# A change to a kernel

A Trainium2 kernel in raw Bass for eight cores. Each change is traced through the code before it is run; then its result is given, and at the end why.

## The inputs

From the reference program:

~~~python
kernel_name = 'mk_adj_resnorm_d1_adj_r2_348090'
_drawn_inputs = setup_inputs
def setup_inputs(seed: int=0):
    np.random.seed(seed)
    _w = jnp.asarray
    def _rec_inputs():
        import jax
        import jax.numpy as jnp
        _gk = jax.random.key(seed)
        x = -9.806e-05 + 1 * jax.random.normal(jax.random.fold_in(_gk, 1), (8192, 128), jnp.float32)
        _w = (1.0 + jnp.arange(8192, dtype=jnp.float32)) ** (-0.5)
        _w = _w / _w.mean()
        _pij = jnp.clip(0.00195312 * _w[:, None] * _w[None, :], 0.0, 1.0)
        _a = jax.random.uniform(jax.random.fold_in(_gk, 2), (8192, 8192)) < _pij
        _a = jnp.logical_or(_a, jnp.eye(8192, dtype=bool))
        _af = _a.astype(jnp.float32)
        adj = _af
        return (x, adj)
    x, adj = _rec_inputs()
    def _L0_gnn_setup():
        import jax, jax.numpy as jnp
        import numpy as np
        N, F_IN, HEADS, F_OUT = (2048, 128, 4, 32)
        DENSITY = 0.05
        key = jax.random.key(seed)
        k_x, k_adj, k_w, k_as, k_ad, k_b = jax.random.split(key, 6)
        x = jax.random.normal(k_x, (N, F_IN), dtype=jnp.float32)
        adj = (jax.random.uniform(k_adj, (N, N)) < DENSITY).astype(jnp.float32)
        adj = jnp.maximum(adj, jnp.eye(N, dtype=jnp.float32))
        weight = jax.random.normal(k_w, (HEADS * F_OUT, F_IN), dtype=jnp.float32) * 0.1
        att_src = jax.random.normal(k_as, (1, HEADS, F_OUT), dtype=jnp.float32) * 0.1
        att_dst = jax.random.normal(k_ad, (1, HEADS, F_OUT), dtype=jnp.float32) * 0.1
        bias = jax.random.normal(k_b, (HEADS * F_OUT,), dtype=jnp.float32) * 0.1
        return {'x': x, 'adj_matrix': adj, 'weight': weight, 'att_src': att_src, 'att_dst': att_dst, 'bias': bias}
    _L0_gnn_all = _L0_gnn_setup()
    _L0_gnn_in = {k: v for k, v in _L0_gnn_all.items() if k in ('weight', 'att_src', 'att_dst', 'bias')}
    del _L0_gnn_all
    return {'x': x, 'adj': adj, 'L0_gnn_weight': _L0_gnn_in['weight'], 'L0_gnn_att_src': _L0_gnn_in['att_src'], 'L0_gnn_att_dst': _L0_gnn_in['att_dst'], 'L0_gnn_bias': _L0_gnn_in['bias']}
def setup_inputs(seed=0):
    import zlib
    import numpy as np
    out = dict(_drawn_inputs(seed))
    spreads = {}
    factors = {}
    for name, (base, spread) in spreads.items():
        noise = np.random.default_rng([zlib.crc32(name.encode()), seed]).standard_normal(out[name].shape)
        drawn = base * np.exp(spread * noise) if base else spread * noise
        out[name] = jnp.asarray(drawn.astype(out[name].dtype))
    for name, factor in factors.items():
        out[name] = (out[name] * factor).astype(out[name].dtype)
    return out
~~~

## The kernel

This version passes the check below.

~~~python
from contextlib import ExitStack
import numpy as np
import concourse.bass as bass
from concourse import mybir
ALU = mybir.AluOpType
ACT = mybir.ActivationFunctionType
AX = mybir.AxisListType
F32 = mybir.dt.float32
F16 = mybir.dt.float16
BF16 = mybir.dt.bfloat16
F8 = mybir.dt.float8e4
P = 128
NCORES = 8
ADJ8 = 1.875
STEEP = 2.0 ** 30
FEATURE_SCALE = 2.0 ** 15
LEAK = 0.2
EPS = 1e-5
RING = 8
ROUND = 2
CHUNK = 8
PIECE = 8
VALS = 3
EARLY_STEPS = 4
HIGH_LAG = 1
LOW_LAG = 2
PART = 2
LAST_BY_TILE = 6
CUT = 2.0 ** -6
GROUPS = ((0, 1), (1, 2), (2, 4), (4, 8))
PE_ORDER = "p0 d0 d1 d2 d3 s0 s1 s2 s3 s4 p1 s5 s6 s7 p2 p3 t p4 b p5 p6 p7".split()
ACT_ORDER = "S p0 d0 d1 d2 d3 c0 p1 c1 p2 c2 p3 E e0 p4 p5 e1 h0 p6 h1 p7 q e2 h2 e3 S c3 h3".split()
DVE_ORDER = ("l0 l1 l2 t0 l3 f0 f1 l4 f2 f3 l5 l6 c0 l7 c1 c2 a f4 k0 b t1 f5 g f6 t2 w0 r1 m0 m1 w1 r2 m2 x0 t3 r3 x1 x2 "
             "w2 c3 m3 w3 k1 x3 f7").split()
ROW_HEADS = (3, 2, 1, 0)
EARLY_ROUNDS = 2
BY_POOL = (2, 3)
ACT_HEADS = (2, 2, 2, 2, 3, 2, 2, 2)
FIRST_HEADS = (2, 2, 1, 2, 2, 2, 2, 1)
def gat_resnorm(nc, xT, x_own, adj, w_nat_in, w_t_in, att_src, att_dst, bias, out):
    K, N = xT.shape
    ND = x_own.shape[0]
    HEADS, FO = att_src.shape[1], att_src.shape[2]
    HF = HEADS * FO
    EXT = HF + 2 * HEADS
    NT, DT = N // P, ND // P
    NR, NCH, NPIECE = NT // ROUND, NT // CHUNK, 2 * NT // PIECE
    V = FO + 1
    HALF = 2 * V
    SPAN = 2 * HALF
    ALONE = HEADS * HALF
    SUMS = ALONE + HEADS * V
    BANK = 512
    PER_BANK = BANK // EXT
    NH = ND // BANK
    NPART = DT // PART
    assert K == P and HF == P and ND == CHUNK * P and HEADS == 4 and SUMS <= BANK and DT == 8
    assert NCH == 8 and HEADS * NT <= 256 and EXT <= 136
    assert RING == NCH and NT % RING == 0 and RING % ROUND == 0 and LAST_BY_TILE <= RING
    with ExitStack() as ctx:
        def sb(name, shape, dt=F32):
            return ctx.enter_context(nc.sbuf_tensor(name, shape, dt))
        def sem(name):
            return ctx.enter_context(nc.semaphore(name))
        ps = ctx.enter_context(nc.psum_tensor("ps", [P, DT, BANK], F32))
        feat = sb("feat", [P, NT, HEADS, SPAN], F16)
        adj_f = sb("adj_f", [P, RING, ND])
        masks = sb("masks", [P, RING, ND])
        hs = sb("hs", [P, NT, EXT])
        d_rows = sb("d_rows", [P, HEADS, ND])
        val = sb("val", [P, VALS, PIECE * HF])
        s_all = sb("s_all", [P, NT, HEADS])
        wgt = sb("wgt", [P, 2, NT, HEADS])
        wgt_n = sb("wgt_n", [P, 2, NT, HEADS])
        w_s16 = sb("w_s16", [P, HEADS], BF16)
        w_abs = sb("w_abs", [P, HF + HEADS])
        x_max = sb("x_max", [P, NCH])
        size_w = sb("size_w", [P, HEADS])
        slack_w = sb("slack_w", [P, HEADS])
        ref_s = sb("ref_s", [P, HEADS])
        d_rel = sb("d_rel", [P, DT, HEADS])
        q_own = sb("q_own", [P, DT, HEADS])
        part_max = sb("part_max", [P, HEADS + 1])
        row_max = sb("row_max", [HEADS + 1, 1])
        diag_max = sb("diag_max", [HEADS + 1, HEADS + 1])
        glob = sb("glob", [P, HEADS + 1])
        head_size = sb("head_size", [P, HEADS])
        inv_size = sb("inv_size", [P, HEADS])
        ident = sb("ident", [P, P])
        ones = sb("ones", [P, P])
        head_mask = sb("head_mask", [P, HEADS])
        w_nat = sb("w_nat", [P, K])
        att = sb("att", [P, 2])
        att_cols = sb("att_cols", [P, 8])
        w_ext = sb("w_ext", [P, EXT])
        w_rep = sb("w_rep", [P, HEADS, P])
        xb = sb("xb", [P, DT, HF])
        bias_rows = sb("bias_rows", [P, HF])
        inv_den = sb("inv_den", [P, DT, HEADS])
        stats = sb("stats", [P, DT, 6])
        mean_var = sb("mean_var", [P, DT, 2])
        var_eps = sb("var_eps", [P, DT])
        rstd = sb("rstd", [P, DT])
        minus_half = sb("minus_half", [P, DT])
        x_cols = adj_f
        x16 = adj_f[:, :, :].bitcast(BF16).rearrange("p c (n k) -> p c n k", k=2)[:, :, :, 1]
        h_of = hs[:, :, 0:HF].rearrange("p t (h f) -> p t h f", h=HEADS)
        s_of = hs[:, :, HF:HF + HEADS]
        d_of = hs[:, 0:DT, HF + HEADS:EXT]
        wgt_s = w_rep[:, :, :].rearrange("p h (a b) -> p (h a b)", a=1).rearrange("p (k t h) -> p k t h", k=2, h=HEADS)
        hs_flat = hs[:, :, :].rearrange("p t k -> p (t k)")
        sums = hs_flat[:, 0:DT * SUMS].rearrange("p (t v) -> p t v", t=DT)
        by_head = sums[:, :, 0:ALONE].rearrange("p t (h q v) -> p t h q v", h=HEADS, q=2)
        tail = sums[:, :, ALONE:SUMS].rearrange("p t (h v) -> p t h v", h=HEADS)
        y = hs_flat[:, DT * SUMS:DT * (SUMS + HF)].rearrange("p (t k) -> p t k", t=DT)
        main = hs_flat[:, DT * (SUMS + HF):DT * (SUMS + HF + HEADS * V)].rearrange("p (t h v) -> p t h v", t=DT, h=HEADS)
        m_f8 = masks[:, :, :].bitcast(F8).rearrange("p r (n h) -> p r n h", h=4)
        a_f8 = adj_f[:, :, :].bitcast(F8).rearrange("p r (n h) -> p r n h", h=4)
        by_level = feat[:, :, :, :].rearrange("p t h (l k v) -> p t l k h v", l=2, k=2)
        by_kind = feat[:, :, :, :].rearrange("p t h (l k v) -> p l k t h v", l=2, k=2)
        rough = ps[:, 7, 0:HEADS * NT]
        att_psum = ps[:, 7, 0:2 * HEADS]
        w_sums = ps[:, 6, 0:HF + HEADS]
        max_rows = ps[0:HEADS + 1, 6, 0:P]
        max_all = ps[:, 6, P:P + HEADS + 1]
        w_in = sem("w_in")
        att_in = sem("att_in")
        x_in = [sem(f"x_in{c}") for c in range(NCH)]
        own_in = sem("own_in")
        consts = sem("consts")
        w_psum = sem("w_psum")
        w_ready = sem("w_ready")
        att_ready = sem("att_ready")
        rel_ready = sem("rel_ready")
        d_rel_ready = sem("d_rel_ready")
        q_ready = sem("q_ready")
        proj_psum = sem("proj_psum")
        hs_copied = sem("hs_copied")
        d_psum = sem("d_psum")
        d_copied = sem("d_copied")
        x_maxed = sem("x_maxed")
        rough_psum = sem("rough_psum")
        s_ready = sem("s_ready")
        prep = sem("prep")
        max_psum = sem("max_psum")
        exps = sem("exps")
        wgt_ready = sem("wgt_ready")
        val_ready = sem("val_ready")
        high_done = sem("high_done")
        rest_done = sem("rest_done")
        den_done = sem("den_done")
        den_step = sem("den_step")
        den_by_pool = sem("den_by_pool")
        adj_in = [sem(f"adj_in{r}") for r in range(RING // ROUND)]
        cmp_s = sem("cmp_s")
        cmp_v = sem("cmp_v")
        masks_ready = sem("masks_ready")
        tile_used = sem("tile_used")
        sums_done = sem("sums_done")
        sums_out = sem("sums_out")
        epi = sem("epi")
        xb_ready = sem("xb_ready")
        mv_ready = sem("mv_ready")
        rstd_step = sem("rstd_step")
        norm_done = sem("norm_done")
        stored = sem("stored")
        def group_of(jt):
            return next(g for g, (first, end) in enumerate(GROUPS) if first * CHUNK <= jt < end * CHUNK)
        def act_heads(i):
            return FIRST_HEADS[i] if i < len(FIRST_HEADS) else ACT_HEADS[i % len(ACT_HEADS)]
        def by_scalar(i):
            return sum(act_heads(j) > 0 for j in range(i + 1))
        def rows_needed(h):
            return (ROW_HEADS.index(h) + 1) * NH
        def part(k):
            return slice(k * PART, (k + 1) * PART)
        def piece(n):
            return slice(n // 2 * PIECE, (n // 2 + 1) * PIECE), n % 2, val[:, n % VALS, :].rearrange(
                "p (t h f) -> p t h f", t=PIECE, h=HEADS)
        def columns(tiles, level, kind):
            first = level * HALF + kind * V
            return feat[:, tiles, :, first:first + FO]
        def pieces_at(i):
            n = i // 4 + 2
            return (n,) if i >= 8 and i % 4 == 0 and n < NPIECE else ()
        block = ctx.enter_context(nc.Block())
        @block.sync
        def _(sp):
            sp.dma_start(w_nat[:, :], w_nat_in).then_inc(w_in, 16)
            sp.dma_start(w_ext[:, 0:HF], w_t_in).then_inc(w_in, 16)
            for c in range(NCH):
                sp.dma_start(x_cols[:, c, :], xT[:, c * CHUNK * P:(c + 1) * CHUNK * P]).then_inc(x_in[c], 16)
            for r in range(NR):
                slot = r * ROUND % RING
                if r < RING // ROUND:
                    sp.wait_ge(proj_psum, (r + 1) * ROUND)
                    sp.wait_ge(x_maxed, (r + 1) * ROUND)
                    sp.wait_ge(rough_psum, (r + 1) * ROUND)
                    if r == 0:
                        sp.wait_ge(d_psum, HEADS * NH)
                else:
                    sp.wait_ge(tile_used, (r + 1) * ROUND - RING)
                sp.dma_start(adj_f[:, slot:slot + ROUND, :],
                             adj[r * ROUND * P:(r + 1) * ROUND * P, :].rearrange("(j p) n -> p j n", p=P)
                             ).then_inc(adj_in[slot // ROUND], 16)
                if r == RING // ROUND - 1:
                    sp.dma_start(xb[:, :, :], x_own.rearrange("(t p) k -> p t k", p=P)).then_inc(own_in, 16)
                    sp.dma_start(bias_rows[:, :], bias.rearrange("(a n) -> a n", a=1).to_broadcast([P, HF])).then_inc(own_in, 16)
            for k in range(NPART):
                sp.wait_ge(norm_done, k + 1)
                sp.dma_start(out[k * PART * P:(k + 1) * PART * P, :].rearrange("(t p) k -> p t k", p=P),
                             y[:, part(k), :]).then_inc(stored, 16)
            sp.wait_ge(stored, 16 * NPART)
        @block.gpsimd
        def _(gp):
            gp.memset(ident[:, :], 0.0).then_inc(consts, 1)
            gp.memset(head_mask[:, :], 0.0).then_inc(consts, 1)
            gp.memset(ones[:, :], 1.0).then_inc(consts, 1)
            gp.memset(minus_half[:, :], -0.5).then_inc(consts, 1)
            gp.wait_ge(consts, 4)
            gp.affine_select(out=head_mask[:, :], in_=head_mask[:, :], compare_op=ALU.is_gt, fill=1.0,
                             base=0, pattern=[[FO, HEADS]], channel_multiplier=-1).then_inc(consts, 1)
            gp.affine_select(out=ident[:, :], in_=ident[:, :], compare_op=ALU.not_equal, fill=1.0,
                             base=0, pattern=[[-1, P]], channel_multiplier=1).then_inc(consts, 1)
            gp.wait_ge(consts, 6)
            gp.affine_select(out=head_mask[:, :], in_=head_mask[:, :], compare_op=ALU.is_gt, fill=0.0,
                             base=FO, pattern=[[FO, HEADS]], channel_multiplier=-1).then_inc(consts, 1)
            for k, g in enumerate(BY_POOL):
                tiles = slice(GROUPS[g][0] * CHUNK, GROUPS[g][1] * CHUNK)
                last = by_kind[:, :, :, tiles, :, FO]
                gp.wait_ge(exps, g + 1)
                for kind in range(2):
                    op = gp.tensor_scalar(wgt_s[:, kind, tiles, :], wgt[:, kind, tiles, :], FEATURE_SCALE, 1.0, ALU.mult, ALU.mult)
                op.then_inc(den_step, 1)
                gp.wait_ge(den_step, 2 * k + 1)
                for kind in range(2):
                    op = gp.tensor_copy(last[:, 0, kind, :, :], wgt_s[:, kind, tiles, :])
                op.then_inc(den_step, 1)
                gp.wait_ge(den_step, 2 * k + 2)
                for kind in range(2):
                    op = gp.tensor_tensor(last[:, 1, kind, :, :], wgt_s[:, kind, tiles, :], last[:, 0, kind, :, :], ALU.subtract)
                op.then_inc(den_by_pool, 1)
            gp.wait_ge(masks_ready, NR)
            gp.wait_ge(own_in, 32)
            gp.tensor_tensor(xb[:, :, :], xb[:, :, :],
                             bias_rows[:, :].rearrange("p (a n) -> p a n", a=1).to_broadcast([P, DT, HF]),
                             ALU.add).then_inc(xb_ready, 1)
            for k in range(NPART):
                gp.wait_ge(mv_ready, k + 1)
                gp.tensor_scalar(var_eps[:, part(k)], mean_var[:, part(k), 1], EPS, 1.0, ALU.add, ALU.mult).then_inc(rstd_step, 1)
                gp.wait_ge(rstd_step, 2 * k + 1)
                gp.tensor_tensor(rstd[:, part(k)], var_eps[:, part(k)], minus_half[:, part(k)], ALU.pow).then_inc(rstd_step, 1)
        @block.tensor
        def _(pe):
            pe.wait_ge(w_in, 32)
            pe.wait_ge(att_ready, 1)
            pe.matmul(att_psum, w_nat[:, :], att_cols[:, :], start=True, stop=True).then_inc(w_psum, 1)
            pe.wait_ge(w_ready, 3)
            pe.matmul(w_sums, ones[:, :], w_abs[:, :], start=True, stop=True).then_inc(w_psum, 1)
            def rough_terms(c):
                pe.wait_ge(x_in[c], 16)
                if c == 0:
                    pe.wait_ge(w_ready, 4)
                for t in range(CHUNK):
                    place = (c * CHUNK + t) * HEADS
                    mm = pe.matmul(rough[:, place:place + HEADS], x16[:, c, t * P:(t + 1) * P], w_s16[:, :],
                                   start=True, stop=True)
                mm.then_inc(rough_psum, 1)
            def project(c):
                pe.wait_ge(x_in[c], 16)
                if c == 1:
                    pe.wait_ge(d_copied, HEADS * NH)
                if c >= 2:
                    pe.wait_ge(hs_copied, c - 1)
                for t in range(CHUNK):
                    bank, place = 3 * (c % 2) + t // PER_BANK, t % PER_BANK * EXT
                    mm = pe.matmul(ps[:, bank, place:place + EXT], x_cols[:, c, t * P:(t + 1) * P], w_ext[:, :],
                                   start=True, stop=True)
                mm.then_inc(proj_psum, 1)
            def destination_rows(k):
                if k == 0:
                    pe.wait_ge(w_ready, 4)
                for half in range(NH):
                    n = k * NH + half
                    if n >= 3:
                        pe.wait_ge(d_copied, n - 2)
                    pe.matmul(ps[:, 3 + n % 3, :], w_rep[:, ROW_HEADS[k], :], x_cols[:, 0, half * BANK:(half + 1) * BANK],
                              start=True, stop=True).then_inc(d_psum, 1)
            def turn_largest(_):
                pe.wait_ge(prep, 2)
                pe.transpose(max_rows, part_max[:, :], ident[:, :]).then_inc(max_psum, 1)
            def spread_largest(_):
                pe.wait_ge(prep, 4)
                pe.matmul(max_all, ones[0:HEADS + 1, :], diag_max[:, :], start=True, stop=True).then_inc(max_psum, 1)
            for what in PE_ORDER:
                {"s": rough_terms, "p": project, "d": destination_rows, "t": turn_largest, "b": spread_largest}[what[0]](
                    int(what[1:] or 0))
            def products(jt, t):
                slot, nodes = jt % RING, slice(t * P, (t + 1) * P)
                for h in range(HEADS):
                    for level in range(2):
                        pe.matmul(ps[:, t, h * HALF:(h + 1) * HALF], m_f8[:, slot, nodes, h],
                                  feat[:, jt, h, level * HALF:(level + 1) * HALF],
                                  start=jt == 0 and h == 0 and level == 0, stop=False, skip_group_check=True)
                for level in range(2):
                    mm = pe.matmul(ps[:, t, ALONE:SUMS], a_f8[:, slot, nodes, 3], by_level[:, jt, level, 1, :, :],
                                   start=False, stop=jt == NT - 1 and level == 1, skip_group_check=True)
                if jt == NT - 1:
                    mm.then_inc(sums_done, 1)
                elif t == DT - 1:
                    mm.then_inc(tile_used, 1)
            def tile_ready(jt):
                if jt % ROUND == 0:
                    pe.wait_ge(masks_ready, jt // ROUND + 1)
                if jt % PIECE == 0:
                    pe.wait_ge(rest_done, 2 * (jt // PIECE) + 2)
                    for g, (first, _) in enumerate(GROUPS):
                        if jt == first * CHUNK:
                            if g in BY_POOL:
                                pe.wait_ge(den_by_pool, BY_POOL.index(g) + 1)
                            else:
                                pe.wait_ge(den_done, 2 * (g + 1))
            pe.wait_ge(hs_copied, NCH)
            pe.wait_ge(prep, 5)
            for jt in range(NT - LAST_BY_TILE):
                tile_ready(jt)
                for t in range(DT):
                    products(jt, t)
            for t in range(DT):
                for jt in range(NT - LAST_BY_TILE, NT):
                    if t == 0:
                        tile_ready(jt)
                    products(jt, t)
        @block.scalar
        def _(act):
            with nc.allow_non_contiguous_dma(reason="two columns of 128 values"):
                act.dma_start(att[:, 0:1], att_src.rearrange("a h (f o) -> (a h f) o", o=1)).then_inc(att_in, 16)
                act.dma_start(att[:, 1:2], att_dst.rearrange("a h (f o) -> (a h f) o", o=1)).then_inc(att_in, 16)
            def compare(i):
                if i >= RING:
                    act.wait_ge(tile_used, i - RING + 1)
                act.wait_ge(s_ready, group_of(i) + 1)
                if i == 0:
                    act.wait_ge(d_copied, HEADS * NH)
                for h in range(act_heads(i)):
                    op = act.activation(m_f8[:, i % RING, :, h], d_rows[:, h, :], ACT.Sigmoid,
                                        bias=s_all[:, i, h:h + 1], saturate=False)
                op.then_inc(cmp_s, 1)
            def high(n):
                tiles, kind, v = piece(n)
                act.wait_ge(val_ready, n + 1)
                act.activation(columns(tiles, 0, kind), v, ACT.Copy).then_inc(high_done, 1)
            def copy_projected(c):
                act.wait_ge(proj_psum, c + 1)
                for b, first in enumerate(range(0, CHUNK, PER_BANK)):
                    n = min(PER_BANK, CHUNK - first)
                    op = act.activation(hs[:, c * CHUNK + first:c * CHUNK + first + n, :],
                                        ps[:, 3 * (c % 2) + b, 0:n * EXT].rearrange("p (t k) -> p t k", t=n), ACT.Copy)
                op.then_inc(hs_copied, 1)
            def copy_row(k):
                for half in range(NH):
                    n = k * NH + half
                    act.wait_ge(d_psum, n + 1)
                    act.activation(d_rows[:, ROW_HEADS[k], half * BANK:(half + 1) * BANK], ps[:, 3 + n % 3, :],
                                   ACT.Copy).then_inc(d_copied, 1)
            def exponentials(g):
                tiles = slice(GROUPS[g][0] * CHUNK, GROUPS[g][1] * CHUNK)
                act.wait_ge(rel_ready, g + 1)
                act.activation(wgt[:, 0, tiles, :], s_of[:, tiles, :], ACT.Exp, scale=1.0 / STEEP)
                act.activation(wgt[:, 1, tiles, :], s_of[:, tiles, :], ACT.Exp, scale=LEAK / STEEP).then_inc(exps, 1)
            def own_exponentials(_):
                act.wait_ge(d_rel_ready, 1)
                act.activation(q_own[:, :, :], d_rel[:, :, :], ACT.Exp, scale=(1.0 - LEAK) / STEEP).then_inc(q_ready, 1)
            def load_table(func):
                return lambda _: act.preload_act_table(func)
            for what in ACT_ORDER:
                {"S": load_table(ACT.Sigmoid), "E": load_table(ACT.Exp), "p": copy_projected, "d": copy_row,
                 "e": exponentials, "q": own_exponentials, "h": high, "c": compare}[what[0]](int(what[1:] or 0))
            for i in range(EARLY_STEPS, NT):
                compare(i)
                for n in pieces_at(i - HIGH_LAG):
                    high(n)
            for k in range(NPART):
                act.wait_ge(sums_done, (k + 1) * PART)
                act.activation(sums[:, part(k), :], ps[:, part(k), 0:SUMS], ACT.Copy).then_inc(sums_out, 1)
        @block.vector
        def _(dve):
            dve.wait_ge(att_in, 32)
            dve.wait_ge(consts, 7)
            dve.tensor_scalar(att_cols[:, 0:HEADS], head_mask[:, :], att[:, 0:1], STEEP, ALU.mult, ALU.mult)
            dve.tensor_scalar(att_cols[:, HEADS:8], head_mask[:, :], att[:, 1:2], STEEP, ALU.mult, ALU.mult).then_inc(att_ready, 1)
            dve.wait_ge(w_psum, 1)
            dve.wait_ge(w_in, 32)
            dve.tensor_copy(w_ext[:, HF:EXT], att_psum).then_inc(w_ready, 1)
            dve.tensor_copy(w_s16[:, :], att_psum[:, 0:HEADS]).then_inc(w_ready, 1)
            dve.wait_ge(w_ready, 1)
            dve.tensor_reduce(w_abs[:, :], w_ext[:, 0:HF + HEADS].rearrange("p (k o) -> p k o", o=1), AX.X, ALU.max,
                              apply_absolute_value=True).then_inc(w_ready, 1)
            dve.tensor_copy(w_rep[:, :, :], att_psum[:, HEADS:8].rearrange("p (h o) -> p h o", o=1)
                            .to_broadcast([P, HEADS, P])).then_inc(w_ready, 1)
            dve.wait_ge(w_psum, 2)
            dve.tensor_reduce(size_w[:, :], w_sums[:, 0:HF].rearrange("p (h f) -> p h f", h=HEADS), AX.X, ALU.max)
            dve.tensor_scalar(slack_w[:, :], w_sums[:, HF:HF + HEADS], CUT, None, ALU.mult).then_inc(w_ready, 1)
            rows_there = set()
            def comparison(i, h):
                if h not in rows_there:
                    dve.wait_ge(d_copied, rows_needed(h))
                    rows_there.add(h)
                return dve.tensor_scalar(m_f8[:, i % RING, :, h], d_rows[:, h, :],
                                         s_all[:, i, h:h + 1], 0.0, ALU.add, ALU.is_gt, saturate=False)
            early = set()
            def compare_last_head(i):
                dve.wait_ge(s_ready, group_of(i) + 1)
                comparison(i, HEADS - 1)
                early.add(i)
            def compare(i):
                if i >= RING:
                    dve.wait_ge(tile_used, i - RING + 1)
                dve.wait_ge(s_ready, group_of(i) + 1)
                for h in range(act_heads(i), HEADS - (i in early)):
                    op = comparison(i, h)
                op.then_inc(cmp_v, 1)
            def keep_edges(r):
                first = r * ROUND
                slots = slice(first % RING, first % RING + ROUND)
                dve.wait_ge(cmp_v, first + ROUND)
                dve.wait_ge(cmp_s, by_scalar(first + ROUND - 1))
                dve.wait_ge(adj_in[first % RING // ROUND], 16 * (first // RING + 1))
                dve.tensor_tensor(masks[:, slots, :], masks[:, slots, :], adj_f[:, slots, :], ALU.min).then_inc(masks_ready, 1)
            def multiply(n):
                tiles, kind, v = piece(n)
                dve.tensor_tensor(v, h_of[:, tiles, :, :],
                                  wgt_n[:, kind, tiles, :].rearrange("p t (h o) -> p t h o", o=1)
                                  .to_broadcast([P, PIECE, HEADS, FO]), ALU.mult).then_inc(val_ready, 1)
            def low(n):
                tiles, kind, v = piece(n)
                dve.wait_ge(high_done, n + 1)
                dve.tensor_tensor(columns(tiles, 1, kind), v, columns(tiles, 0, kind), ALU.subtract).then_inc(rest_done, 1)
            def terms(g):
                tiles = slice(GROUPS[g][0] * CHUNK, GROUPS[g][1] * CHUNK)
                dve.wait_ge(hs_copied, GROUPS[g][1])
                dve.tensor_copy(s_all[:, tiles, :], s_of[:, tiles, :]).then_inc(s_ready, 1)
            def relative(g):
                n = (GROUPS[g][1] - GROUPS[g][0]) * CHUNK
                tiles = slice(GROUPS[g][0] * CHUNK, GROUPS[g][1] * CHUNK)
                dve.wait_ge(s_ready, g + 1)
                dve.tensor_tensor(s_of[:, tiles, :], s_all[:, tiles, :],
                                  ref_s[:, :].rearrange("p (a h) -> p a h", a=1).to_broadcast([P, n, HEADS]),
                                  ALU.subtract).then_inc(rel_ready, 1)
            def weights(g):
                n = (GROUPS[g][1] - GROUPS[g][0]) * CHUNK
                tiles = slice(GROUPS[g][0] * CHUNK, GROUPS[g][1] * CHUNK)
                last = by_kind[:, :, :, tiles, :, FO]
                dve.wait_ge(exps, g + 1)
                for kind in range(2):
                    op = dve.scalar_tensor_tensor(out=wgt_n[:, kind, tiles, :], in0=wgt[:, kind, tiles, :],
                                                  scalar=FEATURE_SCALE,
                                                  in1=inv_size[:, :].rearrange("p (a h) -> p a h", a=1)
                                                  .to_broadcast([P, n, HEADS]), op0=ALU.mult, op1=ALU.mult)
                op.then_inc(wgt_ready, 1)
                if g in BY_POOL:
                    dve.wait_ge(wgt_ready, g + 1)
                    return
                for kind in range(2):
                    op = dve.tensor_scalar(last[:, 0, kind, :, :], wgt[:, kind, tiles, :], FEATURE_SCALE, None, ALU.mult)
                op.then_inc(den_done, 1)
                dve.wait_ge(den_done, 2 * g + 1)
                for kind in range(2):
                    op = dve.scalar_tensor_tensor(out=last[:, 1, kind, :, :], in0=wgt[:, kind, tiles, :],
                                                  scalar=FEATURE_SCALE, in1=last[:, 0, kind, :, :],
                                                  op0=ALU.mult, op1=ALU.subtract)
                op.then_inc(den_done, 1)
                dve.wait_ge(wgt_ready, g + 1)
            def largest(c):
                dve.wait_ge(x_in[c], 16)
                dve.tensor_reduce(x_max[:, c:c + 1], x_cols[:, c, :], AX.X, ALU.max,
                                  apply_absolute_value=True).then_inc(x_maxed, 1)
            def maxima(_):
                dve.wait_ge(rough_psum, NCH)
                dve.tensor_reduce(part_max[:, 0:HEADS], rough.rearrange("p (t h) -> p h t", h=HEADS), AX.X,
                                  ALU.max).then_inc(prep, 1)
                dve.wait_ge(x_maxed, NCH)
                dve.tensor_reduce(part_max[:, HEADS:HEADS + 1], x_max[:, :], AX.X, ALU.max).then_inc(prep, 1)
            def maxima_of_all(_):
                dve.wait_ge(max_psum, 1)
                dve.tensor_reduce(row_max[:, :], max_rows, AX.X, ALU.max).then_inc(prep, 1)
                dve.wait_ge(prep, 3)
                dve.tensor_scalar(diag_max[:, :], ident[0:HEADS + 1, 0:HEADS + 1], row_max[:, 0:1], None,
                                  ALU.mult).then_inc(prep, 1)
            def references(_):
                dve.wait_ge(max_psum, 2)
                dve.tensor_copy(glob[:, :], max_all).then_inc(prep, 1)
                dve.wait_ge(prep, 5)
                dve.wait_ge(w_ready, 5)
                dve.scalar_tensor_tensor(out=ref_s[:, :], in0=slack_w[:, :], scalar=glob[:, HEADS:HEADS + 1],
                                         in1=glob[:, 0:HEADS], op0=ALU.mult, op1=ALU.add).then_inc(prep, 1)
                dve.tensor_scalar(head_size[:, :], size_w[:, :], glob[:, HEADS:HEADS + 1], 1e-30, ALU.mult,
                                  ALU.max).then_inc(prep, 1)
                dve.wait_ge(prep, 7)
                relative(0)
                dve.reciprocal(inv_size[:, :], head_size[:, :]).then_inc(prep, 1)
                dve.tensor_tensor(d_rel[:, :, :], d_of, ref_s[:, :].rearrange("p (a h) -> p a h", a=1)
                                  .to_broadcast([P, DT, HEADS]), ALU.add).then_inc(d_rel_ready, 1)
                dve.wait_ge(prep, 8)
            for what in DVE_ORDER:
                {"t": terms, "r": relative, "w": weights, "m": multiply, "x": low, "c": compare, "k": keep_edges,
                 "l": largest, "f": compare_last_head, "a": maxima, "b": maxima_of_all, "g": references}[what[0]](int(what[1:] or 0))
            EPI = 8
            def attention(k):
                tiles = part(k)
                dve.wait_ge(sums_out, k + 1)
                if k == 0:
                    dve.wait_ge(q_ready, 1)
                for t in range(tiles.start, tiles.stop):
                    op = dve.scalar_tensor_tensor(out=tail[:, t, :, :], in0=tail[:, t, :, :], scalar=1.0 / ADJ8,
                                                  in1=by_head[:, t, :, 1, :], op0=ALU.mult, op1=ALU.subtract)
                op.then_inc(epi, 1)
                for t in range(tiles.start, tiles.stop):
                    op = dve.tensor_tensor(main[:, t, :, :], by_head[:, t, :, 0, :],
                                           q_own[:, t, :].rearrange("p (h o) -> p h o", o=1)
                                           .to_broadcast([P, HEADS, V]), ALU.mult)
                op.then_inc(epi, 1)
                dve.wait_ge(epi, k * EPI + 2)
                dve.tensor_tensor(main[:, tiles, :, :], main[:, tiles, :, :], tail[:, tiles, :, :],
                                  ALU.add).then_inc(epi, 1)
                dve.wait_ge(epi, k * EPI + 3)
                dve.reciprocal(inv_den[:, tiles, :], main[:, tiles, :, FO]).then_inc(epi, 1)
                dve.wait_ge(epi, k * EPI + 4)
                dve.tensor_tensor(inv_den[:, tiles, :], inv_den[:, tiles, :],
                                  head_size[:, :].rearrange("p (a h) -> p a h", a=1).to_broadcast([P, PART, HEADS]),
                                  ALU.mult).then_inc(epi, 1)
                dve.wait_ge(epi, k * EPI + 5)
                dve.tensor_tensor(y[:, tiles, :].rearrange("p t (h f) -> p t h f", h=HEADS),
                                  main[:, tiles, :, 0:FO],
                                  inv_den[:, tiles, :].rearrange("p t (h o) -> p t h o", o=1)
                                  .to_broadcast([P, PART, HEADS, FO]), ALU.mult).then_inc(epi, 1)
            def residual_stats(k):
                tiles = part(k)
                if k == 0:
                    dve.wait_ge(xb_ready, 1)
                dve.wait_ge(epi, k * EPI + 6)
                dve.tensor_tensor(y[:, tiles, :], y[:, tiles, :], xb[:, tiles, :], ALU.add).then_inc(epi, 1)
                dve.wait_ge(epi, k * EPI + 7)
                for t in range(tiles.start, tiles.stop):
                    op = dve.bn_stats(stats[:, t, :], y[:, t, :])
                op.then_inc(epi, 1)
                dve.wait_ge(epi, k * EPI + 8)
                for t in range(tiles.start, tiles.stop):
                    op = dve.bn_aggr(mean_var[:, t, :], stats[:, t, :])
                op.then_inc(mv_ready, 1)
            def normalise(k):
                tiles = part(k)
                dve.wait_ge(rstd_step, 2 * k + 2)
                for t in range(tiles.start, tiles.stop):
                    op = dve.tensor_scalar(y[:, t, :], y[:, t, :], mean_var[:, t, 0:1], rstd[:, t:t + 1],
                                           ALU.subtract, ALU.mult)
                op.then_inc(norm_done, 1)
            for i in range(EARLY_STEPS, NT):
                compare(i)
                if i % ROUND == 0 and i // ROUND > EARLY_ROUNDS:
                    keep_edges(i // ROUND - 1)
                for n in pieces_at(i - LOW_LAG):
                    low(n)
                for n in pieces_at(i):
                    multiply(n)
            keep_edges(NR - 1)
            for k in range(NPART):
                attention(k)
                residual_stats(k)
                if k > 0:
                    normalise(k - 1)
            normalise(NPART - 1)
def kernel(x, adj, L0_gnn_weight, L0_gnn_att_src, L0_gnn_att_dst, L0_gnn_bias):
    import concourse.bacc as bacc
    from concourse.bass_utils import run_bass_kernel_spmd
    x, adj, weight = np.asarray(x), np.asarray(adj), np.asarray(L0_gnn_weight)
    rows = x.shape[0] // NCORES
    shared = {"in_w_nat": weight, "in_w_t": np.ascontiguousarray(weight.T), "in_att_src": np.asarray(L0_gnn_att_src),
              "in_att_dst": np.asarray(L0_gnn_att_dst), "in_bias": np.asarray(L0_gnn_bias)}
    in_maps = []
    for core in range(NCORES):
        own = slice(core * rows, (core + 1) * rows)
        x_c = np.roll(x, -core * rows, axis=0)
        in_maps.append({"in_xT": np.ascontiguousarray(x_c.T), "in_x_own": np.ascontiguousarray(x[own]),
                        "in_adj": np.roll(np.ascontiguousarray(adj[:, own]), -core * rows, axis=0), **shared})
    nc = bacc.Bacc("TRN2", target_bir_lowering=False, num_devices=NCORES)
    names = ["xT", "x_own", "adj", "w_nat", "w_t", "att_src", "att_dst", "bias"]
    args = [nc.dram_tensor("in_" + n, in_maps[0]["in_" + n].shape, mybir.dt.from_np(in_maps[0]["in_" + n].dtype), kind="ExternalInput").ap()
            for n in names]
    out = nc.dram_tensor("out_rows", (rows, x.shape[1]), F32, kind="ExternalOutput").ap()
    gat_resnorm(nc, *args, out)
    r = run_bass_kernel_spmd(nc, in_maps, core_ids=list(range(NCORES)))
    return np.concatenate([r.results[core]["out_rows"] for core in range(NCORES)], axis=0)
~~~

## The check

Each version is built for the chip and then run in the instruction-level simulator with its race detector on. The run must end, and the outputs must be finite and agree with the reference within bounds. A version can fail by a data race, a semaphore race, a deadlock, NaN or inf, wrong values, a read of memory that it has not written, or a refusal by the build. The simulator fills memory that was never written with NaN and refuses most reads of bytes that still belong to an earlier tile.

## Change 1, to the kernel above

~~~diff
--- before.py
+++ after.py
@@ -24,7 +24,7 @@
 EARLY_STEPS = 4
 HIGH_LAG = 1
 LOW_LAG = 2
-PART = 2
+PARTS = ((0, 2), (2, 4), (4, 6), (6, 7), (7, 8))
 LAST_BY_TILE = 6
 CUT = 2.0 ** -6
 GROUPS = ((0, 1), (1, 2), (2, 4), (4, 8))
@@ -53,8 +53,8 @@
     BANK = 512
     PER_BANK = BANK // EXT
     NH = ND // BANK
-    NPART = DT // PART
-    assert K == P and HF == P and ND == CHUNK * P and HEADS == 4 and SUMS <= BANK and DT == 8
+    NPART = len(PARTS)
+    assert PARTS[-1][1] == DT and K == P and HF == P and ND == CHUNK * P and HEADS == 4 and SUMS <= BANK and DT == 8
     assert NCH == 8 and HEADS * NT <= 256 and EXT <= 136
     assert RING == NCH and NT % RING == 0 and RING % ROUND == 0 and LAST_BY_TILE <= RING
     with ExitStack() as ctx:
@@ -109,11 +109,11 @@
         d_of = hs[:, 0:DT, HF + HEADS:EXT]
         wgt_s = w_rep[:, :, :].rearrange("p h (a b) -> p (h a b)", a=1).rearrange("p (k t h) -> p k t h", k=2, h=HEADS)
         hs_flat = hs[:, :, :].rearrange("p t k -> p (t k)")
-        sums = hs_flat[:, 0:DT * SUMS].rearrange("p (t v) -> p t v", t=DT)
-        by_head = sums[:, :, 0:ALONE].rearrange("p t (h q v) -> p t h q v", h=HEADS, q=2)
-        tail = sums[:, :, ALONE:SUMS].rearrange("p t (h v) -> p t h v", h=HEADS)
-        y = hs_flat[:, DT * SUMS:DT * (SUMS + HF)].rearrange("p (t k) -> p t k", t=DT)
-        main = hs_flat[:, DT * (SUMS + HF):DT * (SUMS + HF + HEADS * V)].rearrange("p (t h v) -> p t h v", t=DT, h=HEADS)
+        by_head = ps[:, :, 0:ALONE].rearrange("p t (h q v) -> p t h q v", h=HEADS, q=2)
+        all_edges = ps[:, :, ALONE:SUMS].rearrange("p t (h v) -> p t h v", h=HEADS)
+        y = hs_flat[:, 0:DT * HF].rearrange("p (t k) -> p t k", t=DT)
+        main = hs_flat[:, DT * HF:DT * (HF + HEADS * V)].rearrange("p (t h v) -> p t h v", t=DT, h=HEADS)
+        others = hs_flat[:, DT * (HF + HEADS * V):DT * (HF + 2 * HEADS * V)].rearrange("p (t h v) -> p t h v", t=DT, h=HEADS)
         m_f8 = masks[:, :, :].bitcast(F8).rearrange("p r (n h) -> p r n h", h=4)
         a_f8 = adj_f[:, :, :].bitcast(F8).rearrange("p r (n h) -> p r n h", h=4)
         by_level = feat[:, :, :, :].rearrange("p t h (l k v) -> p t l k h v", l=2, k=2)
@@ -157,11 +157,11 @@
         masks_ready = sem("masks_ready")
         tile_used = sem("tile_used")
         sums_done = sem("sums_done")
-        sums_out = sem("sums_out")
+        all_edges_out = sem("all_edges_out")
         epi = sem("epi")
         xb_ready = sem("xb_ready")
         mv_ready = sem("mv_ready")
-        rstd_step = sem("rstd_step")
+        rstd_ready = sem("rstd_ready")
         norm_done = sem("norm_done")
         stored = sem("stored")
         def group_of(jt):
@@ -173,7 +173,7 @@
         def rows_needed(h):
             return (ROW_HEADS.index(h) + 1) * NH
         def part(k):
-            return slice(k * PART, (k + 1) * PART)
+            return slice(*PARTS[k])
         def piece(n):
             return slice(n // 2 * PIECE, (n // 2 + 1) * PIECE), n % 2, val[:, n % VALS, :].rearrange(
                 "p (t h f) -> p t h f", t=PIECE, h=HEADS)
@@ -208,7 +208,7 @@
                     sp.dma_start(bias_rows[:, :], bias.rearrange("(a n) -> a n", a=1).to_broadcast([P, HF])).then_inc(own_in, 16)
             for k in range(NPART):
                 sp.wait_ge(norm_done, k + 1)
-                sp.dma_start(out[k * PART * P:(k + 1) * PART * P, :].rearrange("(t p) k -> p t k", p=P),
+                sp.dma_start(out[part(k).start * P:part(k).stop * P, :].rearrange("(t p) k -> p t k", p=P),
                              y[:, part(k), :]).then_inc(stored, 16)
             sp.wait_ge(stored, 16 * NPART)
         @block.gpsimd
@@ -247,9 +247,7 @@
                              ALU.add).then_inc(xb_ready, 1)
             for k in range(NPART):
                 gp.wait_ge(mv_ready, k + 1)
-                gp.tensor_scalar(var_eps[:, part(k)], mean_var[:, part(k), 1], EPS, 1.0, ALU.add, ALU.mult).then_inc(rstd_step, 1)
-                gp.wait_ge(rstd_step, 2 * k + 1)
-                gp.tensor_tensor(rstd[:, part(k)], var_eps[:, part(k)], minus_half[:, part(k)], ALU.pow).then_inc(rstd_step, 1)
+                gp.tensor_tensor(rstd[:, part(k)], var_eps[:, part(k)], minus_half[:, part(k)], ALU.pow).then_inc(rstd_ready, 1)
         @block.tensor
         def _(pe):
             pe.wait_ge(w_in, 32)
@@ -381,8 +379,9 @@
                 for n in pieces_at(i - HIGH_LAG):
                     high(n)
             for k in range(NPART):
-                act.wait_ge(sums_done, (k + 1) * PART)
-                act.activation(sums[:, part(k), :], ps[:, part(k), 0:SUMS], ACT.Copy).then_inc(sums_out, 1)
+                act.wait_ge(sums_done, part(k).stop)
+                act.activation(others[:, part(k), :, :], all_edges[:, part(k), :, :], ACT.Copy,
+                               scale=1.0 / ADJ8).then_inc(all_edges_out, 1)
         @block.vector
         def _(dve):
             dve.wait_ge(att_in, 32)
@@ -505,35 +504,33 @@
             for what in DVE_ORDER:
                 {"t": terms, "r": relative, "w": weights, "m": multiply, "x": low, "c": compare, "k": keep_edges,
                  "l": largest, "f": compare_last_head, "a": maxima, "b": maxima_of_all, "g": references}[what[0]](int(what[1:] or 0))
-            EPI = 8
+            EPI = 9
             def attention(k):
                 tiles = part(k)
-                dve.wait_ge(sums_out, k + 1)
+                n = tiles.stop - tiles.start
+                dve.wait_ge(sums_done, tiles.stop)
                 if k == 0:
                     dve.wait_ge(q_ready, 1)
-                for t in range(tiles.start, tiles.stop):
-                    op = dve.scalar_tensor_tensor(out=tail[:, t, :, :], in0=tail[:, t, :, :], scalar=1.0 / ADJ8,
-                                                  in1=by_head[:, t, :, 1, :], op0=ALU.mult, op1=ALU.subtract)
-                op.then_inc(epi, 1)
-                for t in range(tiles.start, tiles.stop):
-                    op = dve.tensor_tensor(main[:, t, :, :], by_head[:, t, :, 0, :],
-                                           q_own[:, t, :].rearrange("p (h o) -> p h o", o=1)
-                                           .to_broadcast([P, HEADS, V]), ALU.mult)
-                op.then_inc(epi, 1)
+                dve.tensor_tensor(main[:, tiles, :, :], by_head[:, tiles, :, 0, :],
+                                  q_own[:, tiles, :].rearrange("p t (h o) -> p t h o", o=1)
+                                  .to_broadcast([P, n, HEADS, V]), ALU.mult).then_inc(epi, 1)
+                dve.wait_ge(all_edges_out, k + 1)
+                dve.tensor_tensor(others[:, tiles, :, :], others[:, tiles, :, :], by_head[:, tiles, :, 1, :],
+                                  ALU.subtract).then_inc(epi, 1)
                 dve.wait_ge(epi, k * EPI + 2)
-                dve.tensor_tensor(main[:, tiles, :, :], main[:, tiles, :, :], tail[:, tiles, :, :],
+                dve.tensor_tensor(main[:, tiles, :, :], main[:, tiles, :, :], others[:, tiles, :, :],
                                   ALU.add).then_inc(epi, 1)
                 dve.wait_ge(epi, k * EPI + 3)
                 dve.reciprocal(inv_den[:, tiles, :], main[:, tiles, :, FO]).then_inc(epi, 1)
                 dve.wait_ge(epi, k * EPI + 4)
                 dve.tensor_tensor(inv_den[:, tiles, :], inv_den[:, tiles, :],
-                                  head_size[:, :].rearrange("p (a h) -> p a h", a=1).to_broadcast([P, PART, HEADS]),
+                                  head_size[:, :].rearrange("p (a h) -> p a h", a=1).to_broadcast([P, n, HEADS]),
                                   ALU.mult).then_inc(epi, 1)
                 dve.wait_ge(epi, k * EPI + 5)
                 dve.tensor_tensor(y[:, tiles, :].rearrange("p t (h f) -> p t h f", h=HEADS),
                                   main[:, tiles, :, 0:FO],
                                   inv_den[:, tiles, :].rearrange("p t (h o) -> p t h o", o=1)
-                                  .to_broadcast([P, PART, HEADS, FO]), ALU.mult).then_inc(epi, 1)
+                                  .to_broadcast([P, n, HEADS, FO]), ALU.mult).then_inc(epi, 1)
             def residual_stats(k):
                 tiles = part(k)
                 if k == 0:
@@ -547,10 +544,12 @@
                 dve.wait_ge(epi, k * EPI + 8)
                 for t in range(tiles.start, tiles.stop):
                     op = dve.bn_aggr(mean_var[:, t, :], stats[:, t, :])
-                op.then_inc(mv_ready, 1)
+                op.then_inc(epi, 1)
+                dve.wait_ge(epi, k * EPI + 9)
+                dve.tensor_scalar(var_eps[:, tiles], mean_var[:, tiles, 1], EPS, None, ALU.add).then_inc(mv_ready, 1)
             def normalise(k):
                 tiles = part(k)
-                dve.wait_ge(rstd_step, 2 * k + 2)
+                dve.wait_ge(rstd_ready, k + 1)
                 for t in range(tiles.start, tiles.stop):
                     op = dve.tensor_scalar(y[:, t, :], y[:, t, :], mean_var[:, t, 0:1], rstd[:, t:t + 1],
                                            ALU.subtract, ALU.mult)
~~~

### Trace

1. Hunks in order.
- `PART = 2` becomes `PARTS`, five ranges of tiles; `NPART` becomes 5.
- `sums` and `tail` go. `by_head` and `all_edges` now view PSUM `ps`. `y`, `main` and the new `others` are laid out again in `hs_flat`.
- Semaphores: `sums_out` becomes `all_edges_out`, `rstd_step` becomes `rstd_ready`.
- `part(k)` and the store to `out` use `PARTS`.
- Pool loses the `var_eps` step and keeps the `pow`.
- Scalar copies only columns ALONE:SUMS, scaled by 1/ADJ8, into `others`.
- Vector: `EPI = 9`, `attention` reads PSUM directly, shapes use `n`, `var_eps` moves here, `normalise` waits on `rstd_ready`.

2. Layout. V = 33, HALF = 66, ALONE = 264, SUMS = 396, HF = 128. `y` takes elements 0 to 1023 of `hs_flat`, `main` 1024 to 2079 and `others` 2080 to 3135. A row of `hs` holds 64 × 136 = 8704, so all three fit and are disjoint. No allocation grows.

3. Are old contents of `hs` still being read when these bytes are overwritten? The scalar write to `others` follows `sums_done`. That stands behind PE's `rest_done` waits up to 16, and each `low` follows `high_done` and `val_ready`, so the last `multiply` read of `h_of` is complete. The `s_of` reads by the scalar exponentials finished before `exps`, on which vector waited in `weights`. The `d_of` read is covered by `d_rel_ready`, which scalar awaited before `q_own`. The vector writes to `main` and `y` follow the same `sums_done`. Nothing here is unordered.

4. The five parts have stops 2, 4, 6, 7 and 8. `sums_done` rises once per tile at `jt == NT - 1`, to 8. For k=0 the threshold is 2, for k=3 it is 7, for k=4 it is 8. The increment is on the last matmul of bank t, and matmuls complete in program order, as the Trainium skill's TensorE page says. Bank t gets no later write, so PE is out of the banks that a part reads.

5. `epi` values for one part: main 1, others 2, add 3, reciprocal 4, inverse times size 5, y 6, residual 7, bn_stats 8, bn_aggr 9. The waits are k·9+2 through k·9+9. For k=0 the `var_eps` op waits 9; for k=1 the first wait is 11 and the last 18; for k=4 the last is 45, which equals 5 × 9. Vector alone increments `epi`, so no wait can be met by another's count. The counts agree.

6. The moved `var_eps`: vector writes `var_eps[:, tiles]` after `epi` k·9+9 shows `mean_var` complete, then raises `mv_ready`. Pool waits `mv_ready` k+1 and reads `var_eps` and `minus_half`. The memset of `minus_half` closed with `gp.wait_ge(consts, 4)`. Pool raises `rstd_ready` once per part, 1 to 5, and `normalise(k)` waits k+1. The removed `rstd_step` wait only guarded pool's own `var_eps` write, which no longer exists there.

7. Can the tail deadlock? `normalise(k-1)` comes after `residual_stats(k)`, and pool needs only `mv_ready` k for it. The last call waits `rstd_ready` 5, after `mv_ready` 5. SP waits `norm_done` 1 to 5 and finally `stored` 80, five stores of 16 each. The chain ends.

8. Operands. `main = by_head * q_own` has one PSUM input and one SBUF input, and so has `others - by_head`; the limit of one PSUM tensor input is kept. Each pattern has t, h and v besides the partition: [128, 2, 4, 33] for k=0 and [128, 1, 4, 33] for k=4. All SBUF operands start at partition 0. The `None` second scalar appears already in `slack_w`. Outputs go to SBUF in fp32.

9. Values. `others` = all_edges/1.875 − by_head kind 1, exactly the former `tail`. `main` = by_head kind 0 × q, then the sum. The denominator column FO is still column 32 of each head. The arithmetic is unchanged.

10. PSUM banks at the tail. Scalar: `act.wait_ge(sums_done, part(k).stop)`, then a read of `all_edges[:, part(k)]`. Vector: `dve.wait_ge(sums_done, tiles.stop)`, then a read of `by_head[:, tiles, :, 0, :]`. For k=0 both are released by `sums_done` = 2 and both read banks 0 and 1 on all 128 partitions. `tile` = bank here, since `ps` is [P, 8, 512] fp32, 2 KiB per tile. Columns 264 to 395 and columns 0 to 263 differ, but the bank does not.

11. Does any wait separate the two? `dve.wait_ge(all_edges_out, k + 1)` stands after the first vector read, so it orders only the second. Scalar waits on nothing from vector. Vector's earlier `keep_edges(NR - 1)` feeds the masks that PE needs before `sums_done` 2, so vector is free by then; scalar's last comparisons also feed those masks. Both therefore start together on the same semaphore value. `q_ready` was raised long before.

12. Is read against read harmless? The Trainium skill's PSUM page says that two different engines on one bank and quadrant at once collide, a ScalarE read with a VectorE read included and disjoint columns too, and that readers get wrong data. The removed code had scalar alone read these banks, with vector working from SBUF after `sums_out`. For k=3 and k=4 the same pair meets in banks 6 and 7.

13. Elsewhere banks are kept apart: vector reads banks 6 and 7 early, scalar reads 0 to 5, and PE's rewrites wait on `prep`, `w_ready`, `d_copied` or `hs_copied`. So step 10 is the new exposure.

14. Weighing. Layout, counts, operands and values all close. What remains is the unordered pair of scalar and vector reads in banks 0 and 1 at k=0, on practically every schedule. As bytes it is no conflict, since both only read, so a detector that looks only at bytes would let it through; as a bank access it is a conflict. The forecast is a PSUM bank conflict, with a pass as the near alternative.

Verdict before the run: it fails with a data race (chance of passing: 42 in 100).

### Result

The version failed with a data race.

~~~text
PsumBankConflict: PSUM bank conflict (core 0): DVE READ(ps) and the earlier Activation READ(ps) both use PSUM bank 0, partitions 0-31, and nothing orders them: the earlier instruction is Activation instruction #193 and engine DVE is only synchronized with Activation instructions through #192.
Prior Instruction I-5893 : ACT Activation wait:S[sums_done]>=2 out=[dt.float32@hs_set+2080:[[8704, 128], [1, 264]]] in=[dt.float32@ps_set+264:[[4096, 128], [512, 2], [1, 132]], 0, 0.5333333333333333, 0] func=ActivationFunctionType.Copy  update:S[all_edges_out]++1
Current Instruction I-6426 : DVE TensorTensor wait:S[q_ready]>=1 out=[dt.float32@hs_set+1024:[[8704, 128], [1, 264]]] in=[dt.float32@ps_set:[[4096, 128], [512, 2], [66, 4], [1, 33]], dt.float32@q_own_set:[[32, 128], [1, 8], [0, 33]]] op=AluOpType.mult  update:S[epi]++1
~~~

## Trying a fix

Steps 10 to 12 found this: Activation #193 writes `others`, DVE I-6426 writes `main`, both reading PSUM bank 0 unordered. `attention` must await `all_edges_out` before its first `by_head` read; this covers all five parts and keeps the direct PSUM reads.

~~~diff
--- before.py
+++ after.py
@@ -510,4 +510,5 @@
                 n = tiles.stop - tiles.start
                 dve.wait_ge(sums_done, tiles.stop)
+                dve.wait_ge(all_edges_out, k + 1)
                 if k == 0:
                     dve.wait_ge(q_ready, 1)
@@ -515,5 +516,4 @@
                                   q_own[:, tiles, :].rearrange("p t (h o) -> p t h o", o=1)
                                   .to_broadcast([P, n, HEADS, V]), ALU.mult).then_inc(epi, 1)
-                dve.wait_ge(all_edges_out, k + 1)
                 dve.tensor_tensor(others[:, tiles, :, :], others[:, tiles, :, :], by_head[:, tiles, :, 1, :],
                                   ALU.subtract).then_inc(epi, 1)
~~~

Scalar's copy of part k completes before vector touches the same banks, and scalar's next copy reads only banks of later parts. No count changes: `all_edges_out` still rises once per part, to 5. Scalar never waits on vector in this loop, so the moved wait closes no cycle. The remaining risk is a hidden fault in the relaid `hs_flat` or the moved `var_eps`; the waits there were recounted and close, so a pass is likely. Chance of passing: 93 in 100.

The patched version passed the check.

The run confirms that one wait before the first `by_head` read closes the conflict in all five parts, with no second fault behind it; the patched version was not run on a chip. The patch cures the fault. It gives up the overlap of vector's `main` product with scalar's copy of the same part, and leaves the `sums_done` wait redundant. So the wait need not stand on vector's side: scalar could instead wait for `epi` 9k + 1 before its copy, which orders the pair the other way round and gives up the same overlap (not run).

## Why change 1 failed

The skill's PSUM page keeps any two engines apart per bank and quadrant, reads included, and the check's message applies that rule. In the passing kernel, scalar alone copied these banks and vector used the SBUF copy after `sums_out`.

A chip would be harmed if the reads overlap (not run): the page measured ScalarE-read with VectorE-read as `PSUM_COLLISION`, status 1004, with mostly wrong data.

The trace in hindsight. The forecast was right. Steps 10 to 12 decided it: the shared banks, the wait that comes too late, and the bank rule for two readers.

Recounted: the offsets 1024 and 2080, the row of 8704, column 264 and the scale 1/1.875 agree with the message; the `epi` total of 45 and the `stored` total of 80 agree with the code. The patched version keeps both totals.

The result settles step 14's doubt: the detector does report read against read on one bank.

To carry over. When a change lets a second engine read PSUM directly instead of an SBUF copy, compare the two engines' reads by bank and quadrant, not by column, and where they share one, require a wait, on either side, that puts one engine's read after the other's.
